# A change to a kernel

A Trainium2 kernel in raw Bass. Each change is traced through the code before it is run; then its result is given, and at the end why.

## The inputs

From the reference program:

~~~python
kernel_name = 'mk_adj_preln_d2_adj_256_b3ee7e'
_drawn_inputs = setup_inputs
def setup_inputs(seed: int = 0):
    np.random.seed(seed)
    _w = jnp.asarray
    def _rec_inputs():
        import jax
        import jax.numpy as jnp
        _gk = jax.random.key(seed)
        x = -0.0005146 + 1 * jax.random.normal(jax.random.fold_in(_gk, 1), (8, 2048, 256), jnp.float32)
        _a = jax.random.bernoulli(jax.random.fold_in(_gk, 2), 0.015625, (8, 2048, 2048))
        _a = jnp.logical_or(_a, jnp.swapaxes(_a, -1, -2))
        _a = jnp.logical_or(_a, jnp.eye(2048, dtype=bool))
        adj = _a.astype(jnp.int32)
        return x, adj
    x, adj = _rec_inputs()
    def _L0_gnn_setup():
        import jax, jax.numpy as jnp
        import numpy as np
        B, N, C, OUT, S = (4, 2048, 256, 256, 25)
        DENSITY = 0.008
        key = jax.random.key(seed)
        kA, kX, kW = jax.random.split(key, 3)
        A = jax.random.bernoulli(kA, DENSITY, (B, N, N)).astype(jnp.int32)
        X = jax.random.normal(kX, (B, N, C), dtype=jnp.float32)
        W = jax.random.normal(kW, (2 * C, OUT), dtype=jnp.float32) * np.float32(1.0 / np.sqrt(2 * C))
        b = jnp.zeros((OUT,), dtype=jnp.float32)
        return {'A': A, 'X': X, 'W': W, 'b': b}
    _L0_gnn_all = _L0_gnn_setup()
    _L0_gnn_in = {k: v for k, v in _L0_gnn_all.items() if k in ('W', 'b', )}
    del _L0_gnn_all
    def _L1_gnn_setup():
        import jax, jax.numpy as jnp
        import numpy as np
        B, N, F_IN, F_OUT = (8, 2048, 256, 256)
        key = jax.random.key(seed)
        k1, k2, k3, k4 = jax.random.split(key, 4)
        inp = jax.random.normal(k1, (B, N, F_IN), dtype=jnp.float32)
        adj = jax.random.randint(k2, (B, N, N), 0, 2, dtype=jnp.int32)
        W = jax.random.normal(k3, (F_IN, F_OUT), dtype=jnp.float32) * (1.414 * (6.0 / (F_IN + F_OUT)) ** 0.5)
        a = jax.random.normal(k4, (2 * F_OUT, 1), dtype=jnp.float32) * (1.414 * (6.0 / (2 * F_OUT + 1)) ** 0.5)
        return {'inp': inp, 'adj': adj, 'W': W, 'a': a}
    _L1_gnn_all = _L1_gnn_setup()
    _L1_gnn_in = {k: v for k, v in _L1_gnn_all.items() if k in ('W', 'a', )}
    del _L1_gnn_all
    return {
        "x": x,
        "adj": adj,
        "L0_gnn_W": _L0_gnn_in["W"],
        "L0_gnn_b": _L0_gnn_in["b"],
        "L1_gnn_W": _L1_gnn_in["W"],
        "L1_gnn_a": _L1_gnn_in["a"],
    }
def setup_inputs(seed=0):
    import zlib
    import numpy as np
    out = dict(_drawn_inputs(seed))
    spreads = {'L0_gnn_b': (0.0, 0.1)}
    factors = {}
    for name, (base, spread) in spreads.items():
        noise = np.random.default_rng([zlib.crc32(name.encode()), seed]).standard_normal(out[name].shape)
        drawn = base * np.exp(spread * noise) if base else spread * noise
        out[name] = jnp.asarray(drawn.astype(out[name].dtype))
    for name, factor in factors.items():
        out[name] = (out[name] * factor).astype(out[name].dtype)
    return out
~~~

## The kernel

This version passes the check below. Parts that the changes do not touch are left out, as marked.

~~~python
from contextlib import ExitStack
import concourse.bass as bass
from concourse import mybir
fp32 = mybir.dt.float32
bf16 = mybir.dt.bfloat16
i32 = mybir.dt.int32
u8 = mybir.dt.uint8
ALU = mybir.AluOpType
ACT = mybir.ActivationFunctionType
AX = mybir.AxisListType
P = 128
NB, N, C = 8, 2048, 256
TILES = N // P
HALF = N // 2
KEEP = 25
ROWS = N + 1
WORD = 8
WORDS = N // WORD
CHUNKS = (9, 8, 8)
PAIRS = TILES // 2
N_FIRST = 6
EPS = 1e-5
SLOPE = 0.4
BLOCKED = 1e30
C_ID, C_PACK, C_KEY, C_IOTA = 0, P, P + 16, P + 16 + WORDS
C_COLS = C_IOTA + WORD
class Order:
    def __init__(self, sem):
        self.sem, self.n = sem, 0
    def mark(self, instruction):
        instruction.then_inc(self.sem, 1)
        self.n += 1
        return self.n
def graph_layers(nc, x, adj, W0, b0, W1, a1, const_f, const_i, out):
    ctx = ExitStack()
    with ctx:
        def sb(name, shape, dt):
            return ctx.enter_context(nc.sbuf_tensor(name, shape, dt))
        def ps(name, shape, dt):
            return ctx.enter_context(nc.psum_tensor(name, shape, dt))
        def sem(name):
            return ctx.enter_context(nc.semaphore(name))
        table = [nc.dram_tensor(f"h_table{u}", (ROWS, C), fp32).ap() for u in range(2)]
        edges_t = nc.dram_tensor("edges_t", (NB * N, N), u8).ap()
        x1_dram = nc.dram_tensor("x1_rows", (NB * N, C), fp32).ap()
        x_rows = x.rearrange("b n c -> (b n) c")
        adj_rows = adj.rearrange("b n m -> (b n) m")
        out_rows = out.rearrange("b n c -> (b n) c")
        cf = sb("cf", [P, C_COLS], fp32)
        cb = sb("cb", [P, P + 16], bf16)
        ci = sb("ci", [P, WORD], i32)
        ident, identb, pack = cf[:, C_ID:C_ID + P], cb[:, 0:P], cb[:, P:P + 16]
        w0 = sb("w0", [P, 4, C], fp32)
        w1 = sb("w1", [P, 2, C + 1], fp32)
        wa1 = sb("wa1", [P, 2, P], fp32)
        bias0 = sb("bias0", [1, C], fp32)
# ... lines 57 to 59 left out
        xn = [sb(f"xn{u}", [P, 2, C], fp32) for u in range(2)]
        bn6 = sb("bn6", [P, 3, 6], fp32)
        mv = [sb(f"mv{u}", [P, 3, 2], fp32) for u in range(2)]
        std = [sb(f"std{u}", [P, 3], fp32) for u in range(2)]
        rs = [sb(f"rs{u}", [P, 3], fp32) for u in range(2)]
        nmr = [sb(f"nmr{u}", [P, 3], fp32) for u in range(2)]
        lt = sb("lt", [P, 2, 3], fp32)
        ad = [sb(f"ad{u}", [P, N], i32) for u in range(2)]
        sg = sb("sg", [P, N], bf16)
        bits = sg[:, :].rearrange("p (m n) -> p m n", n=P)
        stage = sb("stage", [P, TILES, 8 * P], u8)
        wv = sb("wv", [P, WORDS], fp32)
        wt = sb("wt", [P, WORDS], fp32)
        top = sb("top", [P, 32], fp32)
        topi = sb("topi", [P, KEEP], i32)
# ... lines 75 to 80 left out
        gb = [sb(f"gb{c}", [P, n + (c > 0), C], fp32) for c, n in enumerate(CHUNKS)]
        xl = [sb(f"xl{u}", [P, C], fp32) for u in range(2)]
        hl = [sb(f"hl{u}", [P, 2, C], fp32) for u in range(2)]
        hcat = sb("hcat", [P, 4, P], fp32)
        x1 = [sb(f"x1_{u}", [P, C], fp32) for u in range(2)]
        y1 = sb("y1", [P, C], fp32)
        h1t = sb("h1t", [P, 2, P], fp32)
# ... lines 88 to 90 left out
        s1_all = sb("s1_all", [P, N], fp32)
        s2p = sb("s2p", [P, TILES], fp32)
        s2n = sb("s2n", [P, TILES], fp32)
        edge = [sb(f"edge{u}", [P, 2, N], u8) for u in range(2)]
        nbt = sb("nbt", [P, N], bf16)
        val = [sb(f"val{u}", [P, N], fp32) for u in range(2)]
        lk = sb("lk", [P, N], fp32)
        ex = [sb(f"ex{u}", [P, HALF], fp32) for u in range(2)]
        hz = [sb(f"hz{u}", [P, C], fp32) for u in range(2)]
        m_t = sb("m_t", [P, 3], fp32)
        nb = sb("nb", [P, TILES], fp32)
        za = [sb(f"za{u}", [P, 2], fp32) for u in range(2)]
        zs = sb("zs", [P, 1], fp32)
        rz = sb("rz", [P, TILES], fp32)
        xo = sb("xo", [P, 8, C], fp32)
        go = sb("go", [P, 8, C], fp32)
        ps_av = ps("ps_av", [P, 8 * C], fp32)
        ps_c = ps("ps_c", [P, 1024], fp32)
        ps_t = ps("ps_t", [P, 512], fp32)
        ps_l = ps("ps_l", [P, 512], fp32)
        sgt = ps_c[:, :].bitcast(bf16)
        words = ps_c[:, 0:WORDS]
        S = {n: sem(n) for n in (
            "consts_in", "weights_ready", "ones_ready", "zrow_stored",
            "signed", "signs_transposed", "bits_ready", "edges_ready", "edges_stored", "words_done", "words_read",
            "idx_ready", "stats_ready", "std_ready", "norm_ready", "hn_ready",
            "agg_ready", "cat_transposed", "cat_ready", "out0_done", "y1_ready", "y1_transposed", "h1t_ready",
            "h_done", "h_saved", "h_copied", "s1_copied",
            "blocked_ready", "val_ready", "relu_ready", "leaky_ready", "exp_ready", "hz_ready", "av_done",
# ... lines 120 to 124 left out
        l_in = [sem(f"l_in{u}") for u in range(2)]
        x1_stored = [sem(f"x1_stored{u}") for u in range(2)]
        edge_in = [sem(f"edge_in{u}") for u in range(2)]
        gathered = [sem(f"gathered{c}") for c in range(3)]
        maxed = [sem(f"maxed{c}") for c in range(3)]
        def lk_of(jj, drain):
            return gb[0][:, 0:8, :].rearrange("p k c -> p (k c)") if drain and jj else lk
        SECTIONS = {False: [(0, 0, 1), (2, 1, 3), (6, 3, 4), (8, 4, 5), (10, 5, 7), (14, 7, 8)],
                    True: [(0, 0, 1), (2, 1, 4), (8, 4, 5), (10, 5, 6), (12, 6, 7), (14, 7, 8)]}
        def wait_apart(engine, name, semaphore, value):
            engine.wait_ge(semaphore, value)
            engine.sem_inc(S[name], 1)
        block = ctx.enter_context(nc.Block())
        @block.sync
        def _(sp):
# ... lines 140 to 151 left out
            def load_edge(bt_, t, u):
                sp.dma_start(edge[u][:, :, :], edges_t[bass.ds(bt_ * N + (t % 8) * 2 * P, 2 * P), :]
                             .rearrange("(k p) n -> p k n", p=P)).then_inc(edge_in[u], 16)
            sp.dma_start(cf[:, :], const_f).then_inc(S["consts_in"], 16)
            load_xn(0, 0)
            load_xn(1, 1)
            load_adj(0, 0)
# ... lines 159 to 165 left out
            sp.sem_inc(S["edges_stored"], 16)
# ... lines 167 to 190 left out
            def step(b, tb, t, n, a, l, e, w, last):
# ... lines 192 to 219 left out
                    sp.dma_start(x1_dram[bass.ds(v * P, P), :], x1[u][:, :]).then_inc(x1_stored[u], 16)
                if n:
                    if t == N_FIRST:
                        wait_apart(sp, "sp_passed", maxed[2], b * TILES + 1)
                        wait_apart(sp, "sp_passed", S["cat_transposed"], b * TILES)
                    store_hn(1 - tb, t - N_FIRST, m, u)
                if t % 4 == 3 and l and not (last and t == 15):
# ... lines 227 to 237 left out
            def round_(b, tb, first=False, last=False, drain=False):
                for t in range(TILES):
                    step(b, tb, t, n=0 <= t - N_FIRST < PAIRS and not last and not drain, a=not drain and not (last and t >= 10),
                         l=not drain, e=(not first or t == 15) and not (drain and t == 15), w=not first and not (type(b) is int and b == 1 and t == 0), last=last)
                    if not first:
                        if t == 3:
                            if not (type(b) is int and b == 1):
                                store_out(b - 2, 1, b * 2 - 3)
                            load_xo(b - 1, 0, b * 2 - 2)
                        if t == 11:
                            store_out(b - 1, 0, b * 2 - 2)
                            load_xo(b - 1, 1, b * 2 - 1)
# ... lines 250 to 281 left out
        def _(act):
            def sign(k, a, u):
                act.wait_ge(adj_in[u], k * 16 + 16)
                act.wait_ge(S["words_done"], a)
                nc.scalar.activation(sg[:, :], ad[u][:, :], ACT.Sign).then_inc(S["signed"], 1)
            def evacuate_signs(a, col):
                act.wait_ge(S["signs_transposed"], a + 1)
                nc.scalar.activation(bits, sgt.rearrange("p (m n) -> p m n", n=P), ACT.Square).then_inc(S["bits_ready"], 1)
                act.wait_ge(S["edges_stored"], a // 4 * 16)
                nc.scalar.activation(stage[:, :, bass.ds(col, P)], sgt.rearrange("p (m n) -> p m n", n=P), ACT.Relu
                                     ).then_inc(S["edges_ready"], 1)
            def root(q, u, cols):
                act.wait_ge(S["stats_ready"], q + 1)
                nc.scalar.activation(std[u][:, cols], mv[u][:, cols, 1], ACT.Sqrt, bias=EPS).then_inc(S["std_ready"], 1)
            def norm_pair(q, m, u):
                act.wait_ge(S["norm_ready"], q + 1)
                for k in range(2):
                    ins = nc.scalar.activation(xn[u][:, k, :], xn[u][:, k, :], ACT.Relu,
                                               bias=nmr[u][:, k:k + 1], scale=rs[u][:, k:k + 1])
                ins.then_inc(S["hn_ready"], 1)
            act.wait_ge(S["consts_in"], 16 * 6)
            for m in range(PAIRS):
                u = m % 2
                act.wait_ge(xn_in[u], 16 * (m // 2 + 1))
                root(m, u, slice(0, 2))
                norm_pair(m, m, u)
                if m % 2:
                    sign(m // 4, m // 2, m // 2 % 2)
                    evacuate_signs(m // 2, m // 2 * P)
            def blocked(i, k, jj, u, cols):
                act.wait_ge(edge_in[u], k * 16 + 16)
                act.wait_ge(S["val_ready"], i)
                nc.scalar.activation(nbt[:, cols], edge[u][:, jj, cols], ACT.Identity, scale=BLOCKED, bias=-BLOCKED
                                     ).then_inc(S["blocked_ready"], 1)
            def relu_part(i, j, jj, sweep, drain):
                w = HALF if sweep else N
                act.wait_ge(S["val_ready"], i + 1)
                act.wait_ge(S["exp_ready"], i - drain)
                nc.scalar.activation(lk_of(jj, drain)[:, 0:w], val[jj][:, 0:w], ACT.Relu, scale=1 - SLOPE,
                                     bias=s2p[:, bass.ds(j, 1)]).then_inc(S["relu_ready"], 1)
            def exp_part(i, j, jj, sweep, drain):
                act.wait_ge(S["leaky_ready"], i + 1)
                act.wait_ge(S["av_done"], i)
                bias, q = nb[:, bass.ds(j, 1)], lk_of(jj, drain)
                if sweep == 0:
                    nc.scalar.activation(ex[jj][:, :], q[:, 0:HALF], ACT.Exp, bias=bias, accum_out=za[jj][:, 0:1])
                    nc.scalar.activation(q[:, HALF:N], q[:, HALF:N], ACT.Exp, bias=bias, accum_out=za[jj][:, 1:2]
                                         ).then_inc(S["exp_ready"], 1)
                else:
                    nc.scalar.activation(ex[jj][:, :], q[:, 0:HALF], ACT.Exp, bias=bias).then_inc(S["exp_ready"], 1)
            def flush(f):
                act.wait_ge(S["sweep_done"], f + 1)
                act.wait_ge(S["out_stored"], f * 16)
                nc.scalar.activation(go[:, :, :], ps_av[:, :].rearrange("p (k c) -> p k c", c=C), ACT.Gelu
                                     ).then_inc(S["gelu_done"], 1)
            def step(b, i, u, t, n, a, l, new, old, fl, drain):
# ... lines 338 to 347 left out
                if fl is not None:
                    flush(fl)
                if old:
                    exp_part(it - 2, j2, 0, before, drain)
                if l:
                    act.wait_ge(S["cat_transposed"], v + 1)
                    nc.scalar.copy(hcat[:, :, :], ps_t[:, :].rearrange("p (k n) -> p k n", n=P)).then_inc(S["cat_ready"], 1)
                if old:
                    relu_part(it - 1, j1, 1, before, drain)
                if a:
                    sign(k + 2, v + 4, u)
                if new:
                    blocked(it + 1, k - PAIRS, 1, u, cols)
                if l:
                    root(PAIRS + v, u, slice(0 if n else 2, 3))
                if a:
                    evacuate_signs(v + 4, (v + 4) % 8 * P)
                if l:
                    act.wait_ge(S["y1_transposed"], v + 1)
                    nc.scalar.activation(h1t[:, :, :], ps_t[:, 0:C].rearrange("p (k n) -> p k n", n=P), ACT.Relu
                                         ).then_inc(S["h1t_ready"], 1)
                if old:
                    exp_part(it - 1, j1, 1, before, drain)
                if t == 0 and new:
                    act.wait_ge(S["h_saved"], b * TILES)
                    act.wait_ge(S["hz_ready"], (b - 1) * 32)
# ... lines 374 to 378 left out
                        act.wait_ge(S["h_copied"], b)
                    nc.scalar.copy(h_acc[:, bass.ds(i * 2 + u, 1), :].rearrange("p a c -> p (a c)"), ps_l[:, 0:C + 1])
                    nc.scalar.copy(s1_acc[:, bass.ds((i * 2 + u) * P, P)], ps_l[:, 384:384 + P]).then_inc(S["h_saved"], 1)
                if new:
                    relu_part(it, j, 0, sweep, drain)
                if n:
                    norm_pair(PAIRS + v, (b + 1) * PAIRS + i * 2 + u - N_FIRST, u)
            def round_(b, first=False, last=False, drain=False):
# ... lines 387 to 408 left out
        def _(dve):
            order = S["order"]
            V = nc.vector
            def end_order(o):
                dve.wait_ge(order, o.n)
                dve.sem_clear(order)
# ... lines 415 to 421 left out
                    o.mark(ins)
            def normaliser(o, q, u, cols):
                mean, var = mv[u][:, cols, 0], mv[u][:, cols, 1]
                dve.wait_ge(S["std_ready"], q + 1)
                dve.wait_ge(order, o.n)
                n = o.mark(V.reciprocal(rs[u][:, cols], std[u][:, cols]))
                dve.wait_ge(order, n)
                n = o.mark(V.tensor_tensor(lt[:, 0, cols], rs[u][:, cols], rs[u][:, cols], ALU.mult))
                dve.wait_ge(order, n)
                n = o.mark(V.scalar_tensor_tensor(out=lt[:, 1, cols], in0=var, scalar=EPS, in1=lt[:, 0, cols],
                                                  op0=ALU.add, op1=ALU.mult))
                dve.wait_ge(order, n)
                n = o.mark(V.tensor_scalar(lt[:, 0, cols], lt[:, 1, cols], -0.5, 1.5, ALU.mult, ALU.add))
                dve.wait_ge(order, n)
                n = o.mark(V.tensor_tensor(rs[u][:, cols], rs[u][:, cols], lt[:, 0, cols], ALU.mult))
                dve.wait_ge(order, n)
                V.scalar_tensor_tensor(out=nmr[u][:, cols], in0=mean, scalar=-1.0, in1=rs[u][:, cols],
                                       op0=ALU.mult, op1=ALU.mult).then_inc(S["norm_ready"], 1)
            def read_words(o, a):
                dve.wait_ge(S["words_done"], a + 1)
                n = o.mark(V.scalar_tensor_tensor(out=wt[:, :], in0=words, scalar=0.0, in1=cf[:, C_KEY:C_KEY + WORDS],
                                                  op0=ALU.is_gt, op1=ALU.mult))
                dve.wait_ge(order, n)
                V.tensor_tensor(wv[:, :], wt[:, :], words, ALU.add).then_inc(S["words_read"], 1)
            def search(o, a, u, find_words, find_nodes):
                nodes = cand[:, :, :].rearrange("p k w -> p (k w)")
                work = cand2[:, :, :].rearrange("p k w -> p (k w)")
# ... lines 449 to 494 left out
            def chunk_max(o, c, g, u=0):
                dve.wait_ge(gathered[c], (g + 1) * (16 * CHUNKS[c]))
                if c > 0:
                    dve.wait_ge(maxed[c - 1], g + 2)
                dst = gb[c + 1][:, 0, :] if c < 2 else hl[u][:, 1, :]
                if c == 2:
                    dve.wait_ge(S["cat_transposed"], g)
                V.tensor_reduce(dst, gb[c][:, :, :].rearrange("p k c -> p c k"), AX.X, ALU.max).then_inc(maxed[c], 1)
            o = Order(order)
            V.memset(zrow[:, :], 0.0)
            V.memset(ones[:, :], 1.0).then_inc(S["ones_ready"], 1)
            for c in range(3):
                dve.sem_inc(maxed[c], 1)
            dve.wait_ge(S["consts_in"], 16 * 6)
            o.mark(V.tensor_copy(cb[:, :], cf[:, 0:P + 16]))
            for k in range(2):
                n = o.mark(V.tensor_tensor(lk[:, 0:2 * C].rearrange("p (a o) -> p a o", a=2),
                                           w1[:, k, 0:C].unsqueeze(1).to_broadcast([P, 2, C]),
                                           val[0][:, 0:2 * C].rearrange("p (a o) -> p a o", a=2), ALU.mult))
                dve.wait_ge(order, n)
                n = o.mark(V.tensor_reduce(m_t[:, 0:2], lk[:, 0:2 * C].rearrange("p (a o) -> p a o", a=2), AX.X, ALU.add))
                dve.wait_ge(order, n)
                o.mark(V.tensor_copy(w1[:, k, C:C + 1], m_t[:, 1:2]))
                n = o.mark(V.tensor_copy(wa1[:, k, :], m_t[:, 0:1].to_broadcast([P, P])))
# ... lines 519 to 533 left out
                    search(o, a, (a + 1) % 2, True, a > 0)
            normaliser(o, PAIRS - 1, 1, slice(0, 2))
            chunk_max(o, 0, 0)
            chunk_max(o, 1, 0)
            end_order(o)
            def item_value(o, i, j, jj, sweep):
                if not (type(i) is int and i < 2):
                    wait_apart(dve, "dve_passed", S["leaky_ready"], i - 1)
                wait_apart(dve, "dve_passed", S["blocked_ready"], i + 1)
                if sweep:
                    V.tensor_tensor(val[jj][:, 0:HALF], nbt[:, HALF:N], s1_all[:, HALF:N], ALU.add
                                    ).then_inc(S["val_ready"], 1)
                    return
                n = o.mark(V.tensor_tensor_reduce(out=val[jj][:, :], in0=nbt[:, :], in1=s1_all[:, :], scale=1.0,
                                                  scalar=-3e38, op0=ALU.add, op1=ALU.max, accum_out=m_t[:, 0:1]))
                dve.wait_ge(order, n)
                o.mark(V.tensor_scalar(m_t[:, 1:2], m_t[:, 0:1], SLOPE - 1, s2n[:, bass.ds(j, 1)], ALU.mult, ALU.add))
                n = o.mark(V.tensor_scalar(m_t[:, 2:3], m_t[:, 0:1], -SLOPE, None, ALU.mult))
                dve.wait_ge(order, n)
                V.scalar_tensor_tensor(out=nb[:, bass.ds(j, 1)], in0=m_t[:, 1:2], scalar=0.0, in1=m_t[:, 2:3],
                                       op0=ALU.min, op1=ALU.add).then_inc(S["val_ready"], 1)
            def item_leaky(o, i, jj, sweep, drain):
                w, q = HALF if sweep else N, lk_of(jj, drain)
                dve.wait_ge(S["relu_ready"], i + 1)
                V.scalar_tensor_tensor(out=q[:, 0:w], in0=val[jj][:, 0:w], scalar=SLOPE, in1=q[:, 0:w],
                                       op0=ALU.mult, op1=ALU.add).then_inc(S["leaky_ready"], 1)
            def item_rows(o, i, j, jj, sweep):
                if sweep == 0:
                    dve.wait_ge(S["exp_ready"], i + 1)
                    n = o.mark(V.tensor_tensor(zs[:, :], za[jj][:, 0:1], za[jj][:, 1:2], ALU.add))
                    dve.wait_ge(order, n)
                    n = o.mark(V.reciprocal(rz[:, bass.ds(j, 1)], zs[:, :]))
                    dve.wait_ge(order, n)
                dve.wait_ge(S["av_done"], i)
                V.tensor_scalar(hz[jj][:, :], h_all[:, bass.ds(j, 1), 0:C].rearrange("p a c -> p (a c)"),
                                rz[:, bass.ds(j, 1)], None, ALU.mult).then_inc(S["hz_ready"], 1)
            def flush(o, f):
                dve.wait_ge(S["gelu_done"], f + 1)
                dve.wait_ge(S["xo_in"], f * 16 + 16)
                dve.wait_ge(order, o.n)
                V.tensor_tensor(go[:, :, :], go[:, :, :], xo[:, :, :], ALU.add).then_inc(S["res_ready"], 1)
# ... lines 575 to 581 left out
            def step(o, b, i, u, t, n, words, nodes, l, g, new, old, fl, drain):
# ... lines 583 to 588 left out
                if words:
                    read_words(o, v + 3)
                if l:
                    chunk_max(o, 2, v, u)
                if new and t:
                    item_value(o, it, j, 0, sweep)
                if old:
# ... lines 596 to 614 left out
                    dve.wait_ge(order, n1)
                    V.bn_aggr(mv[u][:, 2, :], bn6[:, 2, :]).then_inc(S["stats_ready"], 1)
                if old:
                    item_leaky(o, it - 1, 1, before, drain)
                if new and not t:
                    take_over(o, b)
                    item_value(o, it, j, 0, sweep)
# ... lines 622 to 624 left out
                    flush(o, fl)
                if l:
                    normaliser(o, PAIRS + v, u, slice(0 if n else 2, 3))
                    dve.wait_ge(S["norm_ready"], PAIRS + v + 1)
                    V.tensor_scalar(y1[:, :], x1[u][:, :], rs[u][:, 2:3], nmr[u][:, 2:3], ALU.mult, ALU.add
                                    ).then_inc(S["y1_ready"], 1)
                if new:
                    item_value(o, it + 1, j + 1, 1, sweep)
                if old and not t:
                    item_rows(o, it - 1, j1, 1, before)
                if nodes:
                    search(o, v + 3, u, words, nodes)
                if new and not t:
                    dve.wait_ge(S["h_copied"], b)
                    o.mark(V.memset(zs[:, :], 0.0))
                if old and t:
                    item_rows(o, it - 1, j1, 1, before)
                if new:
                    item_leaky(o, it, 0, sweep, drain)
                if g:
                    chunk_max(o, 1, v + 1)
            def round_(b, first=False, last=False, drain=False):
                def pair(i, t0):
                    o = Order(order)
# ... lines 649 to 674 left out
        def _(pe):
            T = nc.tensor
# ... lines 677 to 683 left out
            def make_words(a):
                pe.wait_ge(S["bits_ready"], a + 1)
                pe.wait_ge(S["edges_ready"], a + 1)
                for m in range(TILES):
                    ins = T.matmul(words[:, m * 16:(m + 1) * 16], bits[:, m, :], pack, start=True, stop=True)
                ins.then_inc(S["words_done"], 1)
            def av(i, jj):
                pe.wait_ge(S["exp_ready"], i + 1)
                pe.wait_ge(S["hz_ready"], i + 1)
                for k in range(8):
                    ins = T.matmul(ps_av[:, k * C:(k + 1) * C], ex[jj][:, k * P:(k + 1) * P], hz[jj][:, :],
                                   start=False, stop=False)
                ins.then_inc(S["av_done"], 1)
            def open_sweep(f):
# ... lines 698 to 705 left out
            def step(b, i, u, t, a, l, old):
                v = b * TILES + i * 2 + u
                it = (b - 1) * 32 + i * 4 + u * 2
                if l:
                    pe.wait_ge(l_in[u], (b * PAIRS + i) * 32 + 32)
                    pe.wait_ge(maxed[2], v + 2)
                    for k in range(4):
                        ins = T.transpose(ps_t[:, k * P:(k + 1) * P], hl[u][:, k // 2, k % 2 * P:(k % 2 + 1) * P], ident)
                    ins.then_inc(S["cat_transposed"], 1)
# ... lines 715 to 741 left out
                    if t % 8 == 0:
                        close_sweep()
            pe.sem_inc(S["av_done"], 1)
            pe.wait_ge(S["consts_in"], 16 * 6)
            pe.wait_ge(S["ones_ready"], 3)
            pe.wait_ge(S["weights_ready"], 1)
            for a in range(4):
                transpose_signs(a)
                make_words(a)
            def round_(b, first=False, last=False, drain=False):
                def pair(i, t0):
                    for u in range(2):
                        t = t0 + u
                        step(b, i, u, t, a=not drain and not (last and t >= 12), l=not drain,
                             old=not first and not (type(b) is int and b == 1 and t == 0))
                for t0, i0, end in SECTIONS[last]:
                    if end == i0 + 1:
                        pair(i0, t0)
                    else:
                        with pe.Fori(i0, end) as i:
                            pair(i, t0)
# ... lines 763 to 769 left out
def constants():
    import numpy as np
    f = np.zeros((P, C_COLS), np.float32)
    f[:, C_ID:C_ID + P] = np.eye(P)
    f[:, C_KEY:C_KEY + WORDS] = (WORDS - np.arange(WORDS)) * (1 << WORD)
    f[:, C_IOTA:C_IOTA + WORD] = np.arange(WORD)
    for m in range(P):
        f[m, C_PACK + m // WORD] = 2.0 ** (WORD - 1 - m % WORD)
# ... lines 778 to 780 left out
def kernel(x, adj, L0_gnn_W, L0_gnn_b, L1_gnn_W, L1_gnn_a):
# ... lines 782 to 788 left out
    args = [nc.dram_tensor(k, a.shape, mybir.dt.from_np(a.dtype), kind="ExternalInput").ap() for k, a in arrays.items()]
    out = nc.dram_tensor("out_0", (NB, N, C), fp32, kind="ExternalOutput").ap()
# ... lines 791 to 793 left out
~~~

## The check

Each version is built for the chip and then run in the instruction-level simulator with its race detector on. The run must end, and the outputs must be finite and agree with the reference within bounds. A version can fail by a data race, a semaphore race, a deadlock, NaN or inf, wrong values, a read of memory that it has not written, or a refusal by the build. The simulator fills memory that was never written with NaN and refuses most reads of bytes that still belong to an earlier tile.

## Change 1, to the kernel above

~~~diff
--- before.py
+++ after.py
@@ -16,14 +16,17 @@
 ROWS = N + 1
 WORD = 8
 WORDS = N // WORD
-CHUNKS = (9, 8, 8)
+CHUNKS = (13, 12)
 PAIRS = TILES // 2
 N_FIRST = 6
 EPS = 1e-5
 SLOPE = 0.4
 BLOCKED = 1e30
-C_ID, C_PACK, C_KEY, C_IOTA = 0, P, P + 16, P + 16 + WORDS
-C_COLS = C_IOTA + WORD
+C_ID, C_IOTA = 0, P
+C_PACK = C_IOTA + WORD
+C_ONE = C_PACK + 16
+C_KEY = C_ONE + P
+C_COLS = C_KEY + WORDS
 class Order:
     def __init__(self, sem):
         self.sem, self.n = sem, 0
@@ -46,10 +49,11 @@
         x_rows = x.rearrange("b n c -> (b n) c")
         adj_rows = adj.rearrange("b n m -> (b n) m")
         out_rows = out.rearrange("b n c -> (b n) c")
-        cf = sb("cf", [P, C_COLS], fp32)
-        cb = sb("cb", [P, P + 16], bf16)
+        cf = sb("cf", [P, C_PACK], fp32)
+        cb = sb("cb", [P, C_COLS], bf16)
         ci = sb("ci", [P, WORD], i32)
-        ident, identb, pack = cf[:, C_ID:C_ID + P], cb[:, 0:P], cb[:, P:P + 16]
+        ident, identb, pack = cf[:, C_ID:C_ID + P], cb[:, C_ID:C_ID + P], cb[:, C_PACK:C_PACK + 16]
+        one_row, key_row = cb[0:1, C_ONE:C_ONE + P], cb[0:1, C_KEY:C_KEY + WORDS]
         w0 = sb("w0", [P, 4, C], fp32)
         w1 = sb("w1", [P, 2, C + 1], fp32)
         wa1 = sb("wa1", [P, 2, P], fp32)
@@ -60,7 +64,8 @@
         xn = [sb(f"xn{u}", [P, 2, C], fp32) for u in range(2)]
         bn6 = sb("bn6", [P, 3, 6], fp32)
         mv = [sb(f"mv{u}", [P, 3, 2], fp32) for u in range(2)]
-        std = [sb(f"std{u}", [P, 3], fp32) for u in range(2)]
+        lnv = [sb(f"lnv{u}", [P, 3], fp32) for u in range(2)]
+        rs0 = [sb(f"rs0_{u}", [P, 3], fp32) for u in range(2)]
         rs = [sb(f"rs{u}", [P, 3], fp32) for u in range(2)]
         nmr = [sb(f"nmr{u}", [P, 3], fp32) for u in range(2)]
         lt = sb("lt", [P, 2, 3], fp32)
@@ -68,6 +73,7 @@
         sg = sb("sg", [P, N], bf16)
         bits = sg[:, :].rearrange("p (m n) -> p m n", n=P)
         stage = sb("stage", [P, TILES, 8 * P], u8)
+        wb = sb("wb", [P, WORDS], fp32)
         wv = sb("wv", [P, WORDS], fp32)
         wt = sb("wt", [P, WORDS], fp32)
         top = sb("top", [P, 32], fp32)
@@ -94,13 +100,12 @@
         edge = [sb(f"edge{u}", [P, 2, N], u8) for u in range(2)]
         nbt = sb("nbt", [P, N], bf16)
         val = [sb(f"val{u}", [P, N], fp32) for u in range(2)]
-        lk = sb("lk", [P, N], fp32)
-        ex = [sb(f"ex{u}", [P, HALF], fp32) for u in range(2)]
+        lk = [sb(f"lk{u}", [P, N], fp32) for u in range(2)]
         hz = [sb(f"hz{u}", [P, C], fp32) for u in range(2)]
-        m_t = sb("m_t", [P, 3], fp32)
+        m_t = sb("m_t", [P, 2], fp32)
+        m_a = sb("m_a", [P, 2, 2], fp32)
         nb = sb("nb", [P, TILES], fp32)
-        za = [sb(f"za{u}", [P, 2], fp32) for u in range(2)]
-        zs = sb("zs", [P, 1], fp32)
+        za = sb("za", [P, TILES], fp32)
         rz = sb("rz", [P, TILES], fp32)
         xo = sb("xo", [P, 8, C], fp32)
         go = sb("go", [P, 8, C], fp32)
@@ -109,11 +114,11 @@
         ps_t = ps("ps_t", [P, 512], fp32)
         ps_l = ps("ps_l", [P, 512], fp32)
         sgt = ps_c[:, :].bitcast(bf16)
-        words = ps_c[:, 0:WORDS]
+        words, keyed = ps_c[:, 0:WORDS], ps_c[:, WORDS:2 * WORDS]
         S = {n: sem(n) for n in (
             "consts_in", "weights_ready", "ones_ready", "zrow_stored",
-            "signed", "signs_transposed", "bits_ready", "edges_ready", "edges_stored", "words_done", "words_read",
-            "idx_ready", "stats_ready", "std_ready", "norm_ready", "hn_ready",
+            "signed", "signs_transposed", "bits_ready", "edges_ready", "edges_stored", "words_done", "words_scaled", "words_read",
+            "idx_ready", "stats_ready", "ln_ready", "rs0_ready", "norm_ready", "hn_ready",
             "agg_ready", "cat_transposed", "cat_ready", "out0_done", "y1_ready", "y1_transposed", "h1t_ready",
             "h_done", "h_saved", "h_copied", "s1_copied",
             "blocked_ready", "val_ready", "relu_ready", "leaky_ready", "exp_ready", "hz_ready", "av_done",
@@ -125,10 +130,8 @@
         l_in = [sem(f"l_in{u}") for u in range(2)]
         x1_stored = [sem(f"x1_stored{u}") for u in range(2)]
         edge_in = [sem(f"edge_in{u}") for u in range(2)]
-        gathered = [sem(f"gathered{c}") for c in range(3)]
-        maxed = [sem(f"maxed{c}") for c in range(3)]
-        def lk_of(jj, drain):
-            return gb[0][:, 0:8, :].rearrange("p k c -> p (k c)") if drain and jj else lk
+        gathered = [sem(f"gathered{c}") for c in range(len(CHUNKS))]
+        maxed = [sem(f"maxed{c}") for c in range(len(CHUNKS))]
         SECTIONS = {False: [(0, 0, 1), (2, 1, 3), (6, 3, 4), (8, 4, 5), (10, 5, 7), (14, 7, 8)],
                     True: [(0, 0, 1), (2, 1, 4), (8, 4, 5), (10, 5, 6), (12, 6, 7), (14, 7, 8)]}
         def wait_apart(engine, name, semaphore, value):
@@ -152,7 +155,8 @@
             def load_edge(bt_, t, u):
                 sp.dma_start(edge[u][:, :, :], edges_t[bass.ds(bt_ * N + (t % 8) * 2 * P, 2 * P), :]
                              .rearrange("(k p) n -> p k n", p=P)).then_inc(edge_in[u], 16)
-            sp.dma_start(cf[:, :], const_f).then_inc(S["consts_in"], 16)
+            sp.dma_start(cf[:, :], const_f[:, 0:C_PACK]).then_inc(S["consts_in"], 16)
+            sp.dma_start(val[1][:, 0:C_COLS], const_f).then_inc(S["consts_in"], 16)
             load_xn(0, 0)
             load_xn(1, 1)
             load_adj(0, 0)
@@ -220,7 +224,7 @@
                     sp.dma_start(x1_dram[bass.ds(v * P, P), :], x1[u][:, :]).then_inc(x1_stored[u], 16)
                 if n:
                     if t == N_FIRST:
-                        wait_apart(sp, "sp_passed", maxed[2], b * TILES + 1)
+                        wait_apart(sp, "sp_passed", maxed[1], b * TILES + 1)
                         wait_apart(sp, "sp_passed", S["cat_transposed"], b * TILES)
                     store_hn(1 - tb, t - N_FIRST, m, u)
                 if t % 4 == 3 and l and not (last and t == 15):
@@ -290,16 +294,21 @@
                 act.wait_ge(S["edges_stored"], a // 4 * 16)
                 nc.scalar.activation(stage[:, :, bass.ds(col, P)], sgt.rearrange("p (m n) -> p m n", n=P), ACT.Relu
                                      ).then_inc(S["edges_ready"], 1)
+            def scale_words(a):
+                act.wait_ge(S["words_done"], a + 1)
+                nc.scalar.activation(wb[:, :], words, ACT.Identity, scale=float(1 << 20)).then_inc(S["words_scaled"], 1)
             def root(q, u, cols):
                 act.wait_ge(S["stats_ready"], q + 1)
-                nc.scalar.activation(std[u][:, cols], mv[u][:, cols, 1], ACT.Sqrt, bias=EPS).then_inc(S["std_ready"], 1)
+                nc.scalar.activation(lnv[u][:, cols], mv[u][:, cols, 1], ACT.Ln, bias=EPS).then_inc(S["ln_ready"], 1)
+                act.wait_ge(S["ln_ready"], q + 1)
+                nc.scalar.activation(rs0[u][:, cols], lnv[u][:, cols], ACT.Exp, scale=-0.5).then_inc(S["rs0_ready"], 1)
             def norm_pair(q, m, u):
                 act.wait_ge(S["norm_ready"], q + 1)
                 for k in range(2):
                     ins = nc.scalar.activation(xn[u][:, k, :], xn[u][:, k, :], ACT.Relu,
                                                bias=nmr[u][:, k:k + 1], scale=rs[u][:, k:k + 1])
                 ins.then_inc(S["hn_ready"], 1)
-            act.wait_ge(S["consts_in"], 16 * 6)
+            act.wait_ge(S["consts_in"], 16 * 7)
             for m in range(PAIRS):
                 u = m % 2
                 act.wait_ge(xn_in[u], 16 * (m // 2 + 1))
@@ -308,27 +317,27 @@
                 if m % 2:
                     sign(m // 4, m // 2, m // 2 % 2)
                     evacuate_signs(m // 2, m // 2 * P)
+                    scale_words(m // 2)
             def blocked(i, k, jj, u, cols):
                 act.wait_ge(edge_in[u], k * 16 + 16)
                 act.wait_ge(S["val_ready"], i)
                 nc.scalar.activation(nbt[:, cols], edge[u][:, jj, cols], ACT.Identity, scale=BLOCKED, bias=-BLOCKED
                                      ).then_inc(S["blocked_ready"], 1)
-            def relu_part(i, j, jj, sweep, drain):
+            def relu_part(i, j, jj, sweep):
                 w = HALF if sweep else N
                 act.wait_ge(S["val_ready"], i + 1)
-                act.wait_ge(S["exp_ready"], i - drain)
-                nc.scalar.activation(lk_of(jj, drain)[:, 0:w], val[jj][:, 0:w], ACT.Relu, scale=1 - SLOPE,
+                act.wait_ge(S["av_done"], i)
+                nc.scalar.activation(lk[jj][:, 0:w], val[jj][:, 0:w], ACT.Relu, scale=1 - SLOPE,
                                      bias=s2p[:, bass.ds(j, 1)]).then_inc(S["relu_ready"], 1)
-            def exp_part(i, j, jj, sweep, drain):
+            def exp_part(i, j, jj, sweep):
                 act.wait_ge(S["leaky_ready"], i + 1)
-                act.wait_ge(S["av_done"], i)
-                bias, q = nb[:, bass.ds(j, 1)], lk_of(jj, drain)
+                bias = nb[:, bass.ds(j, 1)]
                 if sweep == 0:
-                    nc.scalar.activation(ex[jj][:, :], q[:, 0:HALF], ACT.Exp, bias=bias, accum_out=za[jj][:, 0:1])
-                    nc.scalar.activation(q[:, HALF:N], q[:, HALF:N], ACT.Exp, bias=bias, accum_out=za[jj][:, 1:2]
+                    nc.scalar.activation(lk[jj][:, :], lk[jj][:, :], ACT.Exp, bias=bias, accum_out=za[:, bass.ds(j, 1)]
                                          ).then_inc(S["exp_ready"], 1)
                 else:
-                    nc.scalar.activation(ex[jj][:, :], q[:, 0:HALF], ACT.Exp, bias=bias).then_inc(S["exp_ready"], 1)
+                    nc.scalar.activation(lk[jj][:, 0:HALF], lk[jj][:, 0:HALF], ACT.Exp, bias=bias
+                                         ).then_inc(S["exp_ready"], 1)
             def flush(f):
                 act.wait_ge(S["sweep_done"], f + 1)
                 act.wait_ge(S["out_stored"], f * 16)
@@ -348,26 +357,29 @@
                 if fl is not None:
                     flush(fl)
                 if old:
-                    exp_part(it - 2, j2, 0, before, drain)
+                    exp_part(it - 2, j2, 0, before)
+                    relu_part(it - 1, j1, 1, before)
                 if l:
                     act.wait_ge(S["cat_transposed"], v + 1)
                     nc.scalar.copy(hcat[:, :, :], ps_t[:, :].rearrange("p (k n) -> p k n", n=P)).then_inc(S["cat_ready"], 1)
-                if old:
-                    relu_part(it - 1, j1, 1, before, drain)
+                if new:
+                    blocked(it + 1, k - PAIRS, 1, u, cols)
                 if a:
                     sign(k + 2, v + 4, u)
-                if new:
-                    blocked(it + 1, k - PAIRS, 1, u, cols)
                 if l:
                     root(PAIRS + v, u, slice(0 if n else 2, 3))
                 if a:
                     evacuate_signs(v + 4, (v + 4) % 8 * P)
                 if l:
+                    act.wait_ge(S["norm_ready"], PAIRS + v + 1)
+                    nc.scalar.activation(y1[:, :], x1[u][:, :], ACT.Relu, bias=nmr[u][:, 2:3], scale=rs[u][:, 2:3]
+                                         ).then_inc(S["y1_ready"], 1)
+                if old:
+                    exp_part(it - 1, j1, 1, before)
+                if l:
                     act.wait_ge(S["y1_transposed"], v + 1)
-                    nc.scalar.activation(h1t[:, :, :], ps_t[:, 0:C].rearrange("p (k n) -> p k n", n=P), ACT.Relu
-                                         ).then_inc(S["h1t_ready"], 1)
-                if old:
-                    exp_part(it - 1, j1, 1, before, drain)
+                    nc.scalar.copy(h1t[:, :, :], ps_t[:, 0:C].rearrange("p (k n) -> p k n", n=P)
+                                   ).then_inc(S["h1t_ready"], 1)
                 if t == 0 and new:
                     act.wait_ge(S["h_saved"], b * TILES)
                     act.wait_ge(S["hz_ready"], (b - 1) * 32)
@@ -379,8 +391,10 @@
                         act.wait_ge(S["h_copied"], b)
                     nc.scalar.copy(h_acc[:, bass.ds(i * 2 + u, 1), :].rearrange("p a c -> p (a c)"), ps_l[:, 0:C + 1])
                     nc.scalar.copy(s1_acc[:, bass.ds((i * 2 + u) * P, P)], ps_l[:, 384:384 + P]).then_inc(S["h_saved"], 1)
+                if a:
+                    scale_words(v + 4)
                 if new:
-                    relu_part(it, j, 0, sweep, drain)
+                    relu_part(it, j, 0, sweep)
                 if n:
                     norm_pair(PAIRS + v, (b + 1) * PAIRS + i * 2 + u - N_FIRST, u)
             def round_(b, first=False, last=False, drain=False):
@@ -422,27 +436,22 @@
                     o.mark(ins)
             def normaliser(o, q, u, cols):
                 mean, var = mv[u][:, cols, 0], mv[u][:, cols, 1]
-                dve.wait_ge(S["std_ready"], q + 1)
+                dve.wait_ge(S["rs0_ready"], q + 1)
                 dve.wait_ge(order, o.n)
-                n = o.mark(V.reciprocal(rs[u][:, cols], std[u][:, cols]))
-                dve.wait_ge(order, n)
-                n = o.mark(V.tensor_tensor(lt[:, 0, cols], rs[u][:, cols], rs[u][:, cols], ALU.mult))
+                n = o.mark(V.tensor_tensor(lt[:, 0, cols], rs0[u][:, cols], rs0[u][:, cols], ALU.mult))
                 dve.wait_ge(order, n)
                 n = o.mark(V.scalar_tensor_tensor(out=lt[:, 1, cols], in0=var, scalar=EPS, in1=lt[:, 0, cols],
                                                   op0=ALU.add, op1=ALU.mult))
                 dve.wait_ge(order, n)
                 n = o.mark(V.tensor_scalar(lt[:, 0, cols], lt[:, 1, cols], -0.5, 1.5, ALU.mult, ALU.add))
                 dve.wait_ge(order, n)
-                n = o.mark(V.tensor_tensor(rs[u][:, cols], rs[u][:, cols], lt[:, 0, cols], ALU.mult))
+                n = o.mark(V.tensor_tensor(rs[u][:, cols], rs0[u][:, cols], lt[:, 0, cols], ALU.mult))
                 dve.wait_ge(order, n)
                 V.scalar_tensor_tensor(out=nmr[u][:, cols], in0=mean, scalar=-1.0, in1=rs[u][:, cols],
                                        op0=ALU.mult, op1=ALU.mult).then_inc(S["norm_ready"], 1)
             def read_words(o, a):
-                dve.wait_ge(S["words_done"], a + 1)
-                n = o.mark(V.scalar_tensor_tensor(out=wt[:, :], in0=words, scalar=0.0, in1=cf[:, C_KEY:C_KEY + WORDS],
-                                                  op0=ALU.is_gt, op1=ALU.mult))
-                dve.wait_ge(order, n)
-                V.tensor_tensor(wv[:, :], wt[:, :], words, ALU.add).then_inc(S["words_read"], 1)
+                dve.wait_ge(S["words_scaled"], a + 1)
+                V.tensor_tensor(wv[:, :], keyed, wb[:, :], ALU.min).then_inc(S["words_read"], 1)
             def search(o, a, u, find_words, find_nodes):
                 nodes = cand[:, :, :].rearrange("p k w -> p (k w)")
                 work = cand2[:, :, :].rearrange("p k w -> p (k w)")
@@ -496,23 +505,23 @@
                 dve.wait_ge(gathered[c], (g + 1) * (16 * CHUNKS[c]))
                 if c > 0:
                     dve.wait_ge(maxed[c - 1], g + 2)
-                dst = gb[c + 1][:, 0, :] if c < 2 else hl[u][:, 1, :]
-                if c == 2:
+                dst = gb[1][:, 0, :] if c == 0 else hl[u][:, 1, :]
+                if c:
                     dve.wait_ge(S["cat_transposed"], g)
                 V.tensor_reduce(dst, gb[c][:, :, :].rearrange("p k c -> p c k"), AX.X, ALU.max).then_inc(maxed[c], 1)
             o = Order(order)
             V.memset(zrow[:, :], 0.0)
             V.memset(ones[:, :], 1.0).then_inc(S["ones_ready"], 1)
-            for c in range(3):
+            for c in range(len(CHUNKS)):
                 dve.sem_inc(maxed[c], 1)
-            dve.wait_ge(S["consts_in"], 16 * 6)
-            o.mark(V.tensor_copy(cb[:, :], cf[:, 0:P + 16]))
+            dve.wait_ge(S["consts_in"], 16 * 7)
+            o.mark(V.tensor_copy(cb[:, :], val[1][:, 0:C_COLS]))
             for k in range(2):
-                n = o.mark(V.tensor_tensor(lk[:, 0:2 * C].rearrange("p (a o) -> p a o", a=2),
+                n = o.mark(V.tensor_tensor(lk[0][:, 0:2 * C].rearrange("p (a o) -> p a o", a=2),
                                            w1[:, k, 0:C].unsqueeze(1).to_broadcast([P, 2, C]),
                                            val[0][:, 0:2 * C].rearrange("p (a o) -> p a o", a=2), ALU.mult))
                 dve.wait_ge(order, n)
-                n = o.mark(V.tensor_reduce(m_t[:, 0:2], lk[:, 0:2 * C].rearrange("p (a o) -> p a o", a=2), AX.X, ALU.add))
+                n = o.mark(V.tensor_reduce(m_t[:, 0:2], lk[0][:, 0:2 * C].rearrange("p (a o) -> p a o", a=2), AX.X, ALU.add))
                 dve.wait_ge(order, n)
                 o.mark(V.tensor_copy(w1[:, k, C:C + 1], m_t[:, 1:2]))
                 n = o.mark(V.tensor_copy(wa1[:, k, :], m_t[:, 0:1].to_broadcast([P, P])))
@@ -534,7 +543,6 @@
                     search(o, a, (a + 1) % 2, True, a > 0)
             normaliser(o, PAIRS - 1, 1, slice(0, 2))
             chunk_max(o, 0, 0)
-            chunk_max(o, 1, 0)
             end_order(o)
             def item_value(o, i, j, jj, sweep):
                 if not (type(i) is int and i < 2):
@@ -544,25 +552,27 @@
                     V.tensor_tensor(val[jj][:, 0:HALF], nbt[:, HALF:N], s1_all[:, HALF:N], ALU.add
                                     ).then_inc(S["val_ready"], 1)
                     return
-                n = o.mark(V.tensor_tensor_reduce(out=val[jj][:, :], in0=nbt[:, :], in1=s1_all[:, :], scale=1.0,
-                                                  scalar=-3e38, op0=ALU.add, op1=ALU.max, accum_out=m_t[:, 0:1]))
-                dve.wait_ge(order, n)
-                o.mark(V.tensor_scalar(m_t[:, 1:2], m_t[:, 0:1], SLOPE - 1, s2n[:, bass.ds(j, 1)], ALU.mult, ALU.add))
-                n = o.mark(V.tensor_scalar(m_t[:, 2:3], m_t[:, 0:1], -SLOPE, None, ALU.mult))
-                dve.wait_ge(order, n)
-                V.scalar_tensor_tensor(out=nb[:, bass.ds(j, 1)], in0=m_t[:, 1:2], scalar=0.0, in1=m_t[:, 2:3],
-                                       op0=ALU.min, op1=ALU.add).then_inc(S["val_ready"], 1)
-            def item_leaky(o, i, jj, sweep, drain):
-                w, q = HALF if sweep else N, lk_of(jj, drain)
+                dve.wait_ge(order, o.n)
+                V.tensor_tensor_reduce(out=val[jj][:, :], in0=nbt[:, :], in1=s1_all[:, :], scale=1.0, scalar=-3e38,
+                                       op0=ALU.add, op1=ALU.max, accum_out=m_t[:, jj:jj + 1]
+                                       ).then_inc(S["val_ready"], 1)
+            def item_bounds(o, i, j):
+                dve.wait_ge(S["val_ready"], i + 2)
+                o.mark(V.tensor_scalar(m_a[:, 1, :], m_t[:, :], -SLOPE, None, ALU.mult))
+                n = o.mark(V.scalar_tensor_tensor(out=m_a[:, 0, :], in0=m_t[:, :], scalar=SLOPE - 1,
+                                                  in1=s2n[:, bass.ds(j, 2)], op0=ALU.mult, op1=ALU.add))
+                dve.wait_ge(order, n)
+                o.mark(V.scalar_tensor_tensor(out=nb[:, bass.ds(j, 2)], in0=m_a[:, 0, :], scalar=0.0,
+                                              in1=m_a[:, 1, :], op0=ALU.min, op1=ALU.add))
+            def item_leaky(o, i, jj, sweep):
+                w, q = HALF if sweep else N, lk[jj]
                 dve.wait_ge(S["relu_ready"], i + 1)
                 V.scalar_tensor_tensor(out=q[:, 0:w], in0=val[jj][:, 0:w], scalar=SLOPE, in1=q[:, 0:w],
                                        op0=ALU.mult, op1=ALU.add).then_inc(S["leaky_ready"], 1)
             def item_rows(o, i, j, jj, sweep):
                 if sweep == 0:
                     dve.wait_ge(S["exp_ready"], i + 1)
-                    n = o.mark(V.tensor_tensor(zs[:, :], za[jj][:, 0:1], za[jj][:, 1:2], ALU.add))
-                    dve.wait_ge(order, n)
-                    n = o.mark(V.reciprocal(rz[:, bass.ds(j, 1)], zs[:, :]))
+                    n = o.mark(V.reciprocal(rz[:, bass.ds(j, 1)], za[:, bass.ds(j, 1)]))
                     dve.wait_ge(order, n)
                 dve.wait_ge(S["av_done"], i)
                 V.tensor_scalar(hz[jj][:, :], h_all[:, bass.ds(j, 1), 0:C].rearrange("p a c -> p (a c)"),
@@ -589,7 +599,7 @@
                 if words:
                     read_words(o, v + 3)
                 if l:
-                    chunk_max(o, 2, v, u)
+                    chunk_max(o, 1, v, u)
                 if new and t:
                     item_value(o, it, j, 0, sweep)
                 if old:
@@ -615,7 +625,7 @@
                     dve.wait_ge(order, n1)
                     V.bn_aggr(mv[u][:, 2, :], bn6[:, 2, :]).then_inc(S["stats_ready"], 1)
                 if old:
-                    item_leaky(o, it - 1, 1, before, drain)
+                    item_leaky(o, it - 1, 1, before)
                 if new and not t:
                     take_over(o, b)
                     item_value(o, it, j, 0, sweep)
@@ -625,24 +635,20 @@
                     flush(o, fl)
                 if l:
                     normaliser(o, PAIRS + v, u, slice(0 if n else 2, 3))
-                    dve.wait_ge(S["norm_ready"], PAIRS + v + 1)
-                    V.tensor_scalar(y1[:, :], x1[u][:, :], rs[u][:, 2:3], nmr[u][:, 2:3], ALU.mult, ALU.add
-                                    ).then_inc(S["y1_ready"], 1)
                 if new:
                     item_value(o, it + 1, j + 1, 1, sweep)
                 if old and not t:
                     item_rows(o, it - 1, j1, 1, before)
+                if new and sweep == 0:
+                    item_bounds(o, it, j)
                 if nodes:
                     search(o, v + 3, u, words, nodes)
                 if new and not t:
-                    dve.wait_ge(S["h_copied"], b)
-                    o.mark(V.memset(zs[:, :], 0.0))
+                    wait_apart(dve, "dve_passed", S["h_copied"], b)
                 if old and t:
                     item_rows(o, it - 1, j1, 1, before)
                 if new:
-                    item_leaky(o, it, 0, sweep, drain)
-                if g:
-                    chunk_max(o, 1, v + 1)
+                    item_leaky(o, it, 0, sweep)
             def round_(b, first=False, last=False, drain=False):
                 def pair(i, t0):
                     o = Order(order)
@@ -685,13 +691,16 @@
                 pe.wait_ge(S["bits_ready"], a + 1)
                 pe.wait_ge(S["edges_ready"], a + 1)
                 for m in range(TILES):
-                    ins = T.matmul(words[:, m * 16:(m + 1) * 16], bits[:, m, :], pack, start=True, stop=True)
+                    T.matmul(words[:, m * 16:(m + 1) * 16], bits[:, m, :], pack, start=True, stop=True)
+                T.matmul(keyed, one_row, key_row, start=True, stop=False)
+                for m in range(TILES):
+                    ins = T.matmul(keyed[:, m * 16:(m + 1) * 16], bits[:, m, :], pack, start=False, stop=m == TILES - 1)
                 ins.then_inc(S["words_done"], 1)
             def av(i, jj):
                 pe.wait_ge(S["exp_ready"], i + 1)
                 pe.wait_ge(S["hz_ready"], i + 1)
                 for k in range(8):
-                    ins = T.matmul(ps_av[:, k * C:(k + 1) * C], ex[jj][:, k * P:(k + 1) * P], hz[jj][:, :],
+                    ins = T.matmul(ps_av[:, k * C:(k + 1) * C], lk[jj][:, k * P:(k + 1) * P], hz[jj][:, :],
                                    start=False, stop=False)
                 ins.then_inc(S["av_done"], 1)
             def open_sweep(f):
@@ -708,7 +717,7 @@
                 it = (b - 1) * 32 + i * 4 + u * 2
                 if l:
                     pe.wait_ge(l_in[u], (b * PAIRS + i) * 32 + 32)
-                    pe.wait_ge(maxed[2], v + 2)
+                    pe.wait_ge(maxed[1], v + 2)
                     for k in range(4):
                         ins = T.transpose(ps_t[:, k * P:(k + 1) * P], hl[u][:, k // 2, k % 2 * P:(k % 2 + 1) * P], ident)
                     ins.then_inc(S["cat_transposed"], 1)
@@ -742,7 +751,7 @@
                     if t % 8 == 0:
                         close_sweep()
             pe.sem_inc(S["av_done"], 1)
-            pe.wait_ge(S["consts_in"], 16 * 6)
+            pe.wait_ge(S["consts_in"], 16 * 7)
             pe.wait_ge(S["ones_ready"], 3)
             pe.wait_ge(S["weights_ready"], 1)
             for a in range(4):
@@ -771,6 +780,7 @@
     import numpy as np
     f = np.zeros((P, C_COLS), np.float32)
     f[:, C_ID:C_ID + P] = np.eye(P)
+    f[:, C_ONE:C_ONE + P] = 1.0
     f[:, C_KEY:C_KEY + WORDS] = (WORDS - np.arange(WORDS)) * (1 << WORD)
     f[:, C_IOTA:C_IOTA + WORD] = np.arange(WORD)
     for m in range(P):
~~~

### Trace

1. Hunks in order.
- Constants: `CHUNKS = (13, 12)`; columns become ID 0, IOTA 128, PACK 136, ONE 152, KEY 280, total 536. `cf` shrinks to 136 fp32 columns, `cb` grows to 536 bf16.
- Buffers: `std` becomes `lnv` and `rs0`; `wb` and `m_a` are new; `lk` is a pair; `ex` and `zs` go; `za` is [P, 16]. `keyed` is `ps_c` columns 256..511. `words_scaled`, `ln_ready` and `rs0_ready` are new.
- SP: one more constant DMA, into `val[1]`; `maxed[2]` becomes `maxed[1]`.
- ACT: `scale_words`, Ln/Exp `root`, in-place `exp_part`, `av_done` moved into `relu_part`, `y1` made here, reordered step.
- DVE: shorter `normaliser` and `read_words`, two chunks, new `item_bounds`, `memset(zs)` replaced.
- PE: `keyed` matmuls, `lk` as stationary operand. `constants`: a ones block.

2. Space. `lk` +8192 and `ex` -8192 bytes cancel. `gb` goes from 9+9+9 to 13+13 rows, -1024. `cf` goes 1632 to 544 (-1088), `cb` 288 to 1072 (+784), `wb` +1024. The sum is -304 bytes plus a few tiny tensors. No growth that matters.

3. Constants. Are all columns written before use? `f` is [P, 536], with blocks 0-127, 128-135, 136-151, 152-279 and 280-535 disjoint. `cf` receives 0..135, so ident and iota remain. `cb` is copied from `val[1][:, 0:C_COLS]` after `wait_ge(S["consts_in"], 16 * 7)`: a full total over seven DMAs, so no partial count can satisfy it. `val[1]` is next written by `item_value` with `jj` 1, in a later round. Lines 159 to 165 are left out, so other prologue uses of `val[1]` are not visible. KEY values are (256-j)*256; 256-j needs at most 8 significant bits, exact in bf16.

4. `keyed` in PSUM. `words` and `keyed` share bank 0. The 16 `words` matmuls each start and stop on their own and never accumulate, so later clears do them no harm. Then `T.matmul(keyed, one_row, key_row, start=True, stop=False)` clears the bank's bits and sets them for columns 256..511, and the 16 with `start=False` add. The Trainium skill's PSUM page says a matmul without `first_mm` adds where the bit is set, and none with `first_mm` falls between. Operands are bf16 with K=1, then K=128. Values are right: `keyed` = key + word, at most 65536+255, and `wb` = word*2^20. The min is 0 for word 0, otherwise `keyed`, which equals the old `wt + words`.

5. Order around `ps_c` and `wb`. `scale_words(a)` waits `words_done` a+1, on the last matmul. `read_words(a)` waits `words_scaled` a+1, then increments `words_read`; hence `words_read` now implies that ACT has finished too. The body of `transpose_signs` is left out; a guard there on `words_read` covers both readers. Could ACT overwrite `wb` before DVE reads it? `scale_words(a+1)` needs `words_done` a+2, behind that same reuse of `ps_c`. DVE's input pair is one PSUM and one SBUF operand, which is legal.

6. Does the late `scale_words(v + 4)` deadlock? ACT reaches it after `h_saved`. What follows on ACT is `relu_part(it)` and `norm_pair`. PE's `make_words(v+4)` needs `bits_ready` and `edges_ready`, produced earlier in the same ACT step. DVE's `read_words(v+3)` needs step v-1's scaling. In the prologue a=0..3 it directly follows `evacuate_signs`, needing only PE. No cycle shows.

7. `root` and `normaliser`. Ln increments `ln_ready`, ACT waits q+1, and Exp with scale -0.5 gives (var+eps)^-0.5. DVE computes rs0*(1.5-0.5*(var+eps)*rs0²), the same Newton step. Next use of `lnv[u]` or `rs0[u]` is q+2, after ACT waited `norm_ready` q+1 in `norm_pair` or before `y1`; DVE's reads precede that increment.

8. `y1` on ACT. It waits `norm_ready` PAIRS+v+1, so `rs` and `nmr` are complete. Relu now comes before the transpose and a copy follows it; elementwise Relu commutes with a transpose. The single `y1` is rewritten at v+1 only after ACT waited `y1_transposed` v+1. DVE rewrites `rs[u]` at v+2 after `rs0_ready` from a later ACT instruction on its FIFO queue. For `x1[u]` at v+2, the writer is in lines left out; a writer following `out0_done` is behind `cat_ready`, an ACT instruction issued after `y1(v)`.

9. Does DVE reach `normaliser` while ACT waits for it? DVE first needs `blocked_ready` it+1, `relu_ready` it (the moved `relu_part(it - 1)` is early on ACT) and `cat_ready` through PE. All are issued on ACT before `y1`. `blocked(it+1)` waits `val_ready` it+1, from `item_value(it)`, ahead of `normaliser` even at t=0. This order has no loop.

10. In-place `lk`. `av_done` starts at 1, so `wait_ge(S["av_done"], i)` means `av(i-2)` has read `lk[jj]`. Items 0 and 1 pass at once; item 2 waits for `av(0)`. A middle step with it=8: `relu_part(7)` needs `av(5)`, of the previous step; `relu_part(8)` needs `av(6)`, fed by `exp_part(6)` early in this step and `item_rows(6)`. PE's av calls are left out, but `if t % 8 == 0: close_sweep()` under the old work fits both av calls of the pair in the step. At a sweep's last pair the chain is the same. Exp over all N with one `accum_out` equals the sum of the two halves.

11. `item_bounds`. `m_t` columns 0 and 1 come from two reductions; the wait `val_ready` i+2 covers both. `m_a` is waited through `order`; `nb` = min((SLOPE-1)m+s2n, 0)-SLOPE*m, the old formula. ACT reads `nb` after `leaky_ready` it+1. Does `item_leaky(it)` imply that the `nb` write is done? At t=1..7 `item_rows` waits a cumulative order count after it. At t=0 in the drain, without `search`, only queue order stands between them. The DVE queue is strict FIFO, by the skill's PSUM page, and each op drains before the next, by the skill's VectorE page; that page warns about a same-engine read after write, whereas here the reader is another engine signalled by a later DVE instruction. The residual risk is the detector's view; `memset(zrow)` followed by `memset(ones).then_inc` has the same shape. `m_t` is overwritten only after `dve.wait_ge(order, o.n)`.

12. Chunks. `gb` has 13 slots each. `chunk_max(0)` writes `gb[1][:, 0, :]`; `chunk_max(1, v)` waits `maxed[0]` v+2 (initial 1 plus v+1). PE waits `maxed[1]` v+2, and SP waits `maxed[1]` b*16+1, the last chunk of the prior batch. The gather code is left out. The removed `chunk_max(o, 1, v + 1)` reappears at the start of the next step, where chunk 2 stood.

13. Removed `memset(zs)`: its `h_copied` wait survives through `wait_apart`, before `item_rows` at t=1 reads `h_all`. `read_words` loses an order wait before writing `wv`; whether a wait covers the earlier `search` reads of `wv` is not visible, since `search` is left out.

14. Weighing: no certain fault was found. The riskiest new access is ACT's read of `nb` at t=0, closed by `leaky_ready` coming from a later instruction on the in-order DVE queue; next is the reuse of `lk[jj]`, closed by `act.wait_ge(S["av_done"], i)`. The forecast is a pass, with a data race as the remaining risk.

Verdict before the run: it passes the check (chance of passing: 77 in 100).

### Result

The version passed the check.

## Why change 1 passed

A near version was refused by the build:

~~~text
AssertionError: scalar_tensor_tensor: in0 and in1 cannot both be in PSUM; an instruction reads at most one non-scalar input from PSUM (copy one to SBUF first)
  line 788, in kernel: graph_layers(nc, *args, out)
  line 410, in graph_layers: @block.vector
  line 531, in _: read_words(o, a)
  line 442, in read_words: V.scalar_tensor_tensor(out=wv[:, :], in0=words, scalar=float(1 << 20), in1=keyed,
~~~

From that version to this one (the hunks that bear on the fault; 8 others are left out):

~~~diff
--- before.py
+++ after.py
@@ -71,4 +74,5 @@
         bits = sg[:, :].rearrange("p (m n) -> p m n", n=P)
         stage = sb("stage", [P, TILES, 8 * P], u8)
+        wb = sb("wb", [P, WORDS], fp32)
         wv = sb("wv", [P, WORDS], fp32)
         wt = sb("wt", [P, WORDS], fp32)
@@ -113,5 +118,5 @@
         S = {n: sem(n) for n in (
             "consts_in", "weights_ready", "ones_ready", "zrow_stored",
-            "signed", "signs_transposed", "bits_ready", "edges_ready", "edges_stored", "words_done", "words_read",
+            "signed", "signs_transposed", "bits_ready", "edges_ready", "edges_stored", "words_done", "words_scaled", "words_read",
             "idx_ready", "stats_ready", "ln_ready", "rs0_ready", "norm_ready", "hn_ready",
             "agg_ready", "cat_transposed", "cat_ready", "out0_done", "y1_ready", "y1_transposed", "h1t_ready",
@@ -289,4 +295,7 @@
                 nc.scalar.activation(stage[:, :, bass.ds(col, P)], sgt.rearrange("p (m n) -> p m n", n=P), ACT.Relu
                                      ).then_inc(S["edges_ready"], 1)
+            def scale_words(a):
+                act.wait_ge(S["words_done"], a + 1)
+                nc.scalar.activation(wb[:, :], words, ACT.Identity, scale=float(1 << 20)).then_inc(S["words_scaled"], 1)
             def root(q, u, cols):
                 act.wait_ge(S["stats_ready"], q + 1)
@@ -309,4 +318,5 @@
                     sign(m // 4, m // 2, m // 2 % 2)
                     evacuate_signs(m // 2, m // 2 * P)
+                    scale_words(m // 2)
             def blocked(i, k, jj, u, cols):
                 act.wait_ge(edge_in[u], k * 16 + 16)
@@ -382,4 +392,6 @@
                     nc.scalar.copy(h_acc[:, bass.ds(i * 2 + u, 1), :].rearrange("p a c -> p (a c)"), ps_l[:, 0:C + 1])
                     nc.scalar.copy(s1_acc[:, bass.ds((i * 2 + u) * P, P)], ps_l[:, 384:384 + P]).then_inc(S["h_saved"], 1)
+                if a:
+                    scale_words(v + 4)
                 if new:
                     relu_part(it, j, 0, sweep)
@@ -439,7 +451,6 @@
                                        op0=ALU.mult, op1=ALU.mult).then_inc(S["norm_ready"], 1)
             def read_words(o, a):
-                dve.wait_ge(S["words_done"], a + 1)
-                V.scalar_tensor_tensor(out=wv[:, :], in0=words, scalar=float(1 << 20), in1=keyed,
-                                       op0=ALU.mult, op1=ALU.min).then_inc(S["words_read"], 1)
+                dve.wait_ge(S["words_scaled"], a + 1)
+                V.tensor_tensor(wv[:, :], keyed, wb[:, :], ALU.min).then_inc(S["words_read"], 1)
             def search(o, a, u, find_words, find_nodes):
                 nodes = cand[:, :, :].rearrange("p k w -> p (k w)")
~~~

The change could most easily have broken in `read_words`. The key sum is now formed in PSUM as `keyed`, beside `words` in the same bank, and the old instructions each read only one of them.

The near version put both in one Vector instruction: `in0=words` and `in1=keyed`. The build refused it: "in0 and in1 cannot both be in PSUM". That rule comes from the message. The PSUM page agrees, adding that trn2 reads a second PSUM input as zeros without an error. There the minimum would leave every word 0 (not run).

Here `scale_words` has ScalarE write `words` times 2^20 into the SBUF tensor `wb`. Then `V.tensor_tensor(wv[:, :], keyed, wb[:, :], ALU.min)` has one PSUM input.

The extra hop is ordered by `act.wait_ge(S["words_done"], a + 1)` before ScalarE reads and `dve.wait_ge(S["words_scaled"], a + 1)` before VectorE reads.

The values hold. Keys are at most 65536 and words at most 255, so any nonzero word scaled to at least 1048576 loses the minimum to `keyed`. A zero word gives 0, as the old `is_gt` product did. The `keyed` matmuls accumulate soundly: one `start=True` over all 256 columns, then sixteen with `start=False`.

The trace in hindsight. The forecast was right. Step 5 decided it: "one PSUM and one SBUF operand, which is legal"; step 4 settled the values.

Step 11 is false in "each op drains before the next": the VectorE page says an instruction that is not held starts earlier, and that the drain is no data-visibility fence. The pass settles the checker's view of `nb` at t=0, not the chip's.

Recounted and correct: the -304 bytes of step 2, the `av_done` counts of step 10 and the `maxed` counts of step 12.

Steps 3, 5, 8, 9, 10, 12 and 13 lean partly on left-out lines: other prologue uses of `val[1]`, the guard in `transpose_signs`, the writer of `x1`, the `blocked` call for item `it` and the body of `take_over`, the `av` calls, the gathers and `search`. The run shows no fault there.

To carry over. When a change lets a matmul form a second operand in PSUM, check each Vector instruction for two PSUM tensor inputs, and check that any SBUF copy made to avoid that has a wait before its read and before its reuse.
